# A change to a kernel

A Trainium2 kernel in raw Bass. Each change is traced through the code before it is run; then its result is given, and at the end why.

## The inputs

From the reference program:

~~~python
kernel_name = 'mk_hybrid_d1_jaxref_r8_b0eea7'
~~~

The reference program's inputs, by name, type and shape:

~~~text
L0_attn_a_x: float32 [4, 1024, 128]
L0_attn_a_Wv: float32 [128, 256]
L0_attn_a_bv: float32 [256]
L0_attn_a_Wg: float32 [128, 256]
L0_attn_a_bg: float32 [256]
L0_attn_a_Win: float32 [128, 128]
L0_attn_a_bin_: float32 [128]
L0_attn_a_Wout: float32 [256, 128]
L0_attn_a_bout: float32 [128]
L0_attn_a_g_qq: float32 [128]
L0_attn_a_b_qq: float32 [128]
L0_attn_a_g_qk: float32 [128]
L0_attn_a_b_qk: float32 [128]
L0_attn_a_g_lq: float32 [128]
L0_attn_a_b_lq: float32 [128]
L0_attn_a_g_lk: float32 [128]
L0_attn_a_b_lk: float32 [128]
L0_attn_b_q_w: float32 [16, 64, 128]
L0_attn_b_q_b: float32 [16, 1, 64]
L0_attn_b_k_w: float32 [16, 64, 128]
L0_attn_b_k_b: float32 [16, 1, 64]
L0_attn_b_v_w: float32 [16, 64, 128]
L0_attn_b_v_b: float32 [16, 1, 64]
L0_attn_b_l_w: float32 [128, 1024]
L0_attn_b_l_b: float32 [1, 128]
L0_ffn_Wr: float32 [128, 8]
L0_ffn_W1: float32 [8, 128, 512]
L0_ffn_b1: float32 [8, 512]
L0_ffn_W2: float32 [8, 512, 128]
L0_ffn_b2: float32 [8, 128]
~~~

## The kernel

This version passes the check below. Parts that the changes do not touch are left out, as marked.

~~~python
from contextlib import ExitStack
import concourse.bass as bass
from concourse import mybir
F32 = mybir.dt.float32
F32R = mybir.dt.float32r
BF16 = mybir.dt.bfloat16
U32 = mybir.dt.uint32
I32 = mybir.dt.int32
ALU = mybir.AluOpType
ACT = mybir.ActivationFunctionType
X_AXIS = mybir.AxisListType.X
P = 128
B = 4
S = 1024
T = S // P
HALF = 512
GROUP = 32
INNER = 256
EH = INNER // P
E = 8
CAP = int(S / E * 1.25)
HID = 512
HC = HID // P
SLOTS = E * CAP
ST = SLOTS // P
HEADS = 16
HD = 64
PAIRS = HEADS // 2
EPS = 1e-5
NEWTON = 3
SKIPPED = float(4 * B * SLOTS)
WQ, WK, WV, BQ, BK, BV, WCOLS = 0, P, 2 * P, 3 * P, 3 * P + 1, 3 * P + 2, 4 * P + 2
def bass_hybrid(nc, x, wv, bv, wg, win, wout, bout, cols_a, wr, w1, b1, w2, b2, wqkv, bqk, bvv, wl, bl, out):
    with ExitStack() as keep:
        def sb(name, shape, dt=F32, stack=keep):
            return stack.enter_context(nc.sbuf_tensor(name, shape, dt))
        def sem(name):
            return keep.enter_context(nc.semaphore(name))
        bank = keep.enter_context(nc.psum_tensor("bank", [P, 8, HALF], F32))
        xres = sb("xres", [P, B * T, P])
        xhat = sb("xhat", [P, T, P])
        xhat_r = sb("xhat_r", [P, T, P])
        xT = sb("xT", [P, S])
        xT_r = sb("xT_r", [P, S])
        ident = sb("ident", [P, P])
        stats = sb("stats", [P, 2 * T, 6])
# ... lines 47 to 57 left out
        before = sb("before", [P, P], BF16)
        ones = sb("ones", [P, P], BF16)
        rev = sb("rev", [P, E])
        rowbase = sb("rowbase", [P, B, E])
        bl_sb = sb("bl_sb", [P, P])
        bout_sb = sb("bout_sb", [P, P])
        xslots = nc.dram_tensor("xslots", [B * SLOTS, P], F32, kind="Internal").ap()
        yslots = nc.dram_tensor("yslots", [B * SLOTS, P], F32, kind="Internal").ap()
        load_x0 = sem("load_x0")
        load_x = sem("load_x")
        load_a = sem("load_a")
        load_f = sem("load_f")
        load_c = sem("load_c")
        consts = sem("consts")
        pool_step = sem("pool_step")
        dve_step = sem("dve_step")
        zeroed = sem("zeroed")
        ln_xhat = sem("ln_xhat")
        ln_tr = sem("ln_tr")
        ln_xT = sem("ln_xT")
        a_xproj, a_gproj, a_vproj, a_lktr = sem("a_xproj"), sem("a_gproj"), sem("a_vproj"), sem("a_lktr")
        a_sq, a_sl, a_kv, a_o, a_out = sem("a_sq"), sem("a_sl"), sem("a_kv"), sem("a_o"), sem("a_out")
        a_xs, a_gs, a_v, a_lkt, a_usq = sem("a_xs"), sem("a_gs"), sem("a_v"), sem("a_lkt"), sem("a_usq")
        a_feat, a_vbias, a_u, a_at = sem("a_feat"), sem("a_vbias"), sem("a_u"), sem("a_at")
# ... lines 82 to 86 left out
        c_stage = [sem("c_stage0"), sem("c_stage1")]
        c_proj, c_hi, c_pev, c_dup = (sem(n) for n in ("c_proj", "c_hi", "c_pev", "c_dup"))
        c_qk, c_max, c_exp, c_vs, c_av = (sem(n) for n in ("c_qk", "c_max", "c_exp", "c_vs", "c_av"))
        c_ctx, c_out, c_res = sem("c_ctx"), sem("c_out"), sem("c_res")
        stored = sem("stored")
        scaled = sem("scaled")
        waits = sem("waits")
        def hold(engine, s, value):
            engine.wait_ge(s, value)
            engine.sem_inc(waits, 1)
# ... lines 97 to 99 left out
            def wait(self):
                self.engine.wait_ge(self.sem, self.n)
            def done(self, ins):
                self.n = self.n + 1
                ins.then_inc(self.sem, 1)
            def then(self, ins):
                self.done(ins)
                self.wait()
        per_row = {
            ln_xhat: T, ln_tr: T, ln_xT: 2,
            a_xproj: 2, a_gproj: 4, a_vproj: T, a_lktr: T, a_sq: T, a_sl: T, a_kv: T - 1, a_o: 2 * T, a_out: T,
            a_xs: 2, a_gs: 4, a_v: 4, a_lkt: 2, a_usq: 2, a_feat: 4, a_vbias: 4, a_u: 2, a_at: 2, a_state: T - 1,
            a_gated: 4, a_res: 2,
# ... lines 113 to 115 left out
            c_qk: 2 * T * PAIRS, c_max: 2 * T * PAIRS, c_exp: 2 * T * PAIRS, c_vs: T * PAIRS, c_av: T * PAIRS,
            c_ctx: 2 * PAIRS, c_out: 2 * PAIRS, c_res: 2 * PAIRS,
        }
        def norms_vector(v, step, norms, m=None):
            def row_tile(b, t):
                return xres[:, bass.ds(b * T + t, 1), :].rearrange("p a c -> p (a c)")
            w = len(norms) * T
            for i, (n, b, xh) in enumerate(norms):
                for t in range(T):
                    step.done(nc.vector.bn_stats(stats[:, i * T + t, :], row_tile(b, t)))
            hold(v, dve_step, step.n)
            for t in range(w):
                ins = nc.vector.bn_aggr(meanvar[:, t, :], stats[:, t, :])
            step.then(ins)
            y, z = rstd[:, 0:w], newton[:, 0:w]
            step.then(nc.vector.tensor_scalar(varp[:, 0:w], meanvar[:, 0:w, 1], EPS, None, ALU.add))
            step.done(nc.vector.tensor_scalar(half_var[:, 0:w], varp[:, 0:w], -0.5, None, ALU.mult))
            step.then(nc.vector.tensor_scalar(z.bitcast(I32), varp[:, 0:w].bitcast(I32), 1, None, ALU.arith_shift_right))
            step.then(nc.vector.tensor_tensor(y.bitcast(I32), magic[:, 0:w], z.bitcast(I32), ALU.subtract))
            for _ in range(NEWTON):
                step.then(nc.vector.tensor_tensor(z, y, y, ALU.mult))
                step.then(nc.vector.tensor_tensor(z, z, half_var[:, 0:w], ALU.mult))
                step.then(nc.vector.scalar_tensor_tensor(out=y, in0=z, scalar=1.5, in1=y, op0=ALU.add, op1=ALU.mult))
            if m is not None:
                hold(v, f_ld, 16 * m)
            for i, (n, b, xh) in enumerate(norms):
                if not (isinstance(n, int) and n == 1):
                    v.wait_ge(ln_tr, (n - 1) * T)
                for t in range(T):
                    c = i * T + t
                    nc.vector.tensor_scalar(xh[:, t, :], row_tile(b, t), meanvar[:, c, 0:1], rstd[:, c:c + 1],
                                            ALU.subtract, ALU.mult).then_inc(ln_xhat, 1)
        def bias_vector(v, step, n, b, bias):
            xb = xres[:, bass.ds(b * T, T), :]
            v.wait_ge(ln_xhat, (n + 1) * T)
            step.done(nc.vector.tensor_tensor(xb, xb, bias[:].unsqueeze(1).to_broadcast([P, T, P]), ALU.add))
        def ln_tensor(pe, n, xh, bk):
            for t in range(T):
                pe.wait_ge(ln_xhat, n * T + t + 1)
                nc.tensor.transpose(bank[:, bk + t // 4, (t % 4) * P:(t % 4 + 1) * P], xh[:, t, :], ident[:]).then_inc(ln_tr, 1)
        def ln_scalar(a, n, dst, bk):
            for h in range(2):
                a.wait_ge(ln_tr, n * T + 4 * (h + 1))
                nc.scalar.activation(dst[:, h * HALF:(h + 1) * HALF], bank[:, bk + h, :], ACT.Copy).then_inc(ln_xT, 1)
        def cols(i, n=P):
            return slice(i * n, (i + 1) * n)
# ... lines 162 to 180 left out
        hT = sb("hT", [P, 2, HC, CAP], stack=stage_f)
        yT = sb("yT", [P, SLOTS], stack=stage_f)
        yg = sb("yg", [P, 2, T, P], stack=stage_f)
        LN_ROUTE, LN_MAIN = 0, 5
        TR = [(2, 0, 4), (3, 4, 8), (4, 8, ST)]
        def over_e(t):
            return t.unsqueeze(2).to_broadcast([P, T, E])
# ... lines 188 to 247 left out
            def beside(e):
                if e == 3:
                    positions(pe, m)
# ... lines 251 to 253 left out
        def probs_scalar(a, m):
            a.wait_ge(f_sub, m + 1)
            nc.scalar.activation(ex[:], lg[:], ACT.Exp).then_inc(f_exp, 1)
        def behind_scalar(a, m, n, with_experts):
            def beside(e):
                if e == 3:
                    ln_scalar(a, n, xT_r, LN_ROUTE)
                if e == 5:
                    probs_scalar(a, m)
            if with_experts:
                experts_scalar(a, m - 1, beside)
            else:
                for e in (3, 5):
                    beside(e)
            ln_scalar(a, n + 1, xT, LN_MAIN)
        def last_behind_scalar(a, m, n):
            ln_scalar(a, n, xT_r, LN_ROUTE)
            probs_scalar(a, m)
            experts_scalar(a, m - 1, lambda e: None)
# ... lines 273 to 336 left out
        ROUTE_STEPS = 4 + 5 + 1 + 5 + 3 + 4 + 3
        def norm_steps(rows):
            return rows * T + 5 + 3 * NEWTON
# ... lines 340 to 371 left out
        def load_slots(sp, m, b):
            hold(sp, f_st, 16 * m)
            hold(sp, f_sc, 256 * m)
            sp.dma_start(slots_sb[:], xslots[bass.ds(b * SLOTS, SLOTS), :].rearrange("(i p) c -> p i c", p=P)).then_inc(f_ld, 16)
        def store_slots(sp, m, b):
            hold(sp, f_ys, 3 * (m + 1))
            sp.dma_start(yslots[bass.ds(b * SLOTS, SLOTS), :].rearrange("(i p) c -> p i c", p=P), slots_sb[:]).then_inc(f_st, 16)
        stage_a = ExitStack()
        wv_sb = sb("wv_sb", [P, INNER], stack=stage_a)
        wg_sb = sb("wg_sb", [P, INNER], stack=stage_a)
        win_sb = sb("win_sb", [P, P], stack=stage_a)
        wout_sb = sb("wout_sb", [P, EH, P], stack=stage_a)
        bv_sb = sb("bv_sb", [P, INNER], stack=stage_a)
        ca = sb("ca", [P, 11], stack=stage_a)
        m_quad = sb("m_quad", [P, P], stack=stage_a)
        m_lin = sb("m_lin", [P, P], stack=stage_a)
        base = sb("base", [P, S], stack=stage_a)
        qqT, qkT, lqT, lkT = (sb(n, [P, S], stack=stage_a) for n in ("qqT", "qkT", "lqT", "lkT"))
        gateT = sb("gateT", [P, EH, S], stack=stage_a)
        vpre = sb("vpre", [P, T, INNER], stack=stage_a)
        vact = sb("vact", [P, T, INNER], stack=stage_a)
        lk = sb("lk", [P, T, P], stack=stage_a)
        relu_m = sb("relu_m", [P, S], stack=stage_a)
        relu_sq = sb("relu_sq", [P, S], stack=stage_a)
        lin_m = sb("lin_m", [P, S], stack=stage_a)
        attnT = sb("attnT", [P, S], stack=stage_a)
        state = sb("state", [P, T, INNER], stack=stage_a)
        gatedT = sb("gatedT", [P, EH, S], stack=stage_a)
        KV_BANK = [2, 2, 3, 3, 4, 4, 5]
        def a_tensor(pe, r, n):
            if not (isinstance(r, int) and r <= 2):
                pe.wait_ge(f_ys, 3 * (r - 1))
            for h in range(2):
                pe.wait_ge(ln_xT, 2 * n + h + 1)
                nc.tensor.matmul(bank[:, 2 + h, :], win_sb[:], xT[:, cols(h, HALF)], start=True, stop=True).then_inc(a_xproj, 1)
            pe.wait_ge(ln_xT, 2 * n + 2)
            for e in range(EH):
                for h in range(2):
                    nc.tensor.matmul(bank[:, 4 + 2 * e + h, :], wg_sb[:, cols(e)], xT[:, cols(h, HALF)],
                                     start=True, stop=True).then_inc(a_gproj, 1)
            pe.wait_ge(f_idx, r)
            for t in range(T):
                if t == 4:
                    pe.wait_ge(a_xs, 2 * r + 2)
                nc.tensor.matmul(bank[:, t // 2, cols(t % 2, INNER)], xT[:, cols(t)], wv_sb[:],
                                 start=True, stop=True).then_inc(a_vproj, 1)
            pe.wait_ge(a_gs, 4 * r + 2)
            pe.wait_ge(a_feat, 4 * r + 1)
            for t in range(T):
# ... lines 421 to 446 left out
            pe.wait_ge(a_gated, 4 * r + 4)
            for t in range(T):
                for e in range(EH):
                    ins = nc.tensor.matmul(bank[:, 2 + t // 4, cols(t % 4)], gatedT[:, e, cols(t)], wout_sb[:, e, :],
                                           start=(e == 0), stop=(e == EH - 1))
                ins.then_inc(a_out, 1)
            pe.wait_ge(a_res, 2 * r + 2)
        def a_scalar(a, r):
            for h in range(2):
                a.wait_ge(a_xproj, 2 * r + h + 1)
                nc.scalar.activation(base[:, cols(h, HALF)], bank[:, 2 + h, :], ACT.Silu, bias=ca[:, 2:3]).then_inc(a_xs, 1)
            for e in range(EH):
                for h in range(2):
                    a.wait_ge(a_gproj, 4 * r + 2 * e + h + 1)
                    nc.scalar.activation(gateT[:, e, cols(h, HALF)], bank[:, 4 + 2 * e + h, :], ACT.Silu,
                                         bias=ca[:, e:e + 1]).then_inc(a_gs, 1)
            for k in range(4):
                a.wait_ge(a_vbias, 4 * r + k + 1)
                nc.scalar.activation(vact[:, 2 * k:2 * k + 2, :], vpre[:, 2 * k:2 * k + 2, :], ACT.Silu).then_inc(a_v, 1)
            for h in range(2):
                a.wait_ge(a_lktr, T * r + 4 * (h + 1))
                nc.scalar.activation(lk[:, 4 * h:4 * h + 4, :], bank[:, 4 + h, :].rearrange("p (t c) -> p t c", c=P),
                                     ACT.Copy).then_inc(a_lkt, 1)
            for h in range(2):
                a.wait_ge(a_u, 2 * r + h + 1)
                nc.scalar.activation(relu_sq[:, cols(h, HALF)], relu_m[:, cols(h, HALF)], ACT.Square).then_inc(a_usq, 1)
        def a_vector(v, step, r, n, b):
            bias_vector(v, step, n, b, bout_sb)
            v.wait_ge(a_xs, 2 * r + 2)
            for dst, c in ((lkT, 9), (qkT, 5), (qqT, 3), (lqT, 7)):
                nc.vector.tensor_scalar(dst[:], base[:], ca[:, c:c + 1], ca[:, c + 1:c + 2], ALU.mult, ALU.add).then_inc(a_feat, 1)
            for k in range(4):
                v.wait_ge(a_vproj, T * r + 2 * (k + 1))
                nc.vector.tensor_tensor(vpre[:, 2 * k:2 * k + 2, :], bank[:, k, :].rearrange("p (t c) -> p t c", c=INNER),
                                        bv_sb[:].unsqueeze(1).to_broadcast([P, 2, INNER]), ALU.add).then_inc(a_vbias, 1)
            for h in range(2):
                v.wait_ge(a_sq, T * r + 4 * (h + 1))
# ... lines 484 to 487 left out
            for h in range(2):
                v.wait_ge(a_sl, T * r + 4 * (h + 1))
                step.done(nc.vector.tensor_tensor(
                    lin_m[:, cols(h, HALF)].rearrange("p (t c) -> p t c", c=P),
                    bank[:, h, :].rearrange("p (t c) -> p t c", c=P),
                    m_lin[:].unsqueeze(1).to_broadcast([P, 4, P]), ALU.mult))
            step.wait()
            for h in range(2):
                v.wait_ge(a_usq, 2 * r + h + 1)
                nc.vector.tensor_tensor(attnT[:, cols(h, HALF)], relu_sq[:, cols(h, HALF)], lin_m[:, cols(h, HALF)],
                                        ALU.add).then_inc(a_at, 1)
            for t in range(1, T):
                v.wait_ge(a_kv, 7 * r + min(t + t % 2, T - 1))
# ... lines 501 to 506 left out
            for e in range(EH):
                for h in range(2):
                    v.wait_ge(a_o, 2 * T * r + T * e + 4 * (h + 1))
                    nc.vector.tensor_tensor(gatedT[:, e, cols(h, HALF)], bank[:, (6 if e == 0 else 0) + h, :],
                                            gateT[:, e, cols(h, HALF)], ALU.mult).then_inc(a_gated, 1)
            for h in range(2):
                v.wait_ge(a_out, T * r + 4 * (h + 1))
                xr = xres[:, bass.ds(b * T + 4 * h, 4), :]
                nc.vector.tensor_tensor(xr, bank[:, 2 + h, :].rearrange("p (t c) -> p t c", c=P), xr, ALU.add).then_inc(a_res, 1)
            hold(v, a_res, 2 * r + 2)
        stage_a.close()
        stage_c = ExitStack()
        wall = sb("wall", [P, PAIRS, WCOLS], stack=stage_c)
        wl_sb = sb("wl_sb", [P, PAIRS, P], stack=stage_c)
        ws = [sb(f"ws{i}", [P, WCOLS], stack=stage_c) for i in range(2)]
        qst = [[sb(f"q{i}{h}", [P, 2, S], F32R, stack=stage_c) for h in range(2)] for i in range(2)]
        kst = [[sb(f"k{i}{h}", [P, S], F32R, stack=stage_c) for h in range(2)] for i in range(2)]
        vst = [sb(f"v{i}", [P, T, P], stack=stage_c) for i in range(2)]
# ... lines 525 to 530 left out
        SC = [(0, 1), (2, 3)]
        CX = (4, 5)
        PJ = (6, 7)
        FIRST_PJ = (7, 2, 3, 4, 6, 5)
        SPAN = 2 * T
        def rows(h):
            return slice(h * HD, (h + 1) * HD)
        def project(pe, par, pi, k, bk):
            w = ws[par]
            if k == 0:
                pe.wait_ge(c_stage[par], 8 * (pi - par + 2))
            if k < 4:
                ins = nc.tensor.matmul(bank[:, bk, :], w[:, (WQ if k < 2 else WK):(WQ if k < 2 else WK) + P],
                                       xT[:, cols(k % 2, HALF)], start=True, stop=True)
            else:
                for t in range(4):
                    ins = nc.tensor.matmul(bank[:, bk, cols(t)], xT[:, cols(4 * (k - 4) + t)], w[:, WV:WV + P],
                                           start=True, stop=True)
            ins.then_inc(c_proj, 1)
        def out_tensor(pe, pi, pair_row, n, last):
            if n == 0:
                pe.wait_ge(c_ctx, 2 * (pi + 1))
# ... lines 553 to 566 left out
        def proj_hi(a, par, pr_i, k, bk):
            w = ws[par]
            a.wait_ge(c_proj, 6 * pr_i + k + 1)
            for h in range(2):
                r = rows(h)
                dst = qst[par][h][r, 0, cols(k % 2, HALF)] if k < 2 else kst[par][h][r, cols(k % 2, HALF)]
                bias = w[r, BQ:BQ + 1] if k < 2 else w[r, BK:BK + 1]
                nc.scalar.activation(dst, bank[r, bk, :], ACT.Identity, bias=bias).then_inc(c_hi, 1)
        def proj_lo(v, par, pr_i, k, bk):
            w = ws[par]
            if k >= 4:
                v.wait_ge(c_proj, 6 * pr_i + k + 1)
                nc.vector.tensor_tensor(vst[par][:, 4 * (k - 4):4 * (k - 3), :],
                                        bank[:, bk, :].rearrange("p (t c) -> p t c", c=P),
                                        w[:, BV:BV + P].unsqueeze(1).to_broadcast([P, 4, P]), ALU.add).then_inc(c_pev, 1)
                return
            for h in range(2):
                r, o = rows(h), rows(1 - h)
                v.wait_ge(c_hi, 8 * pr_i + 2 * k + h + 1)
                if k < 2:
                    hi, lo = qst[par][h][r, 0, cols(k, HALF)], qst[par][h][r, 1, cols(k, HALF)]
                    bias = w[r, BQ:BQ + 1]
                else:
                    hi, lo = kst[par][h][r, cols(k - 2, HALF)], kst[par][h][o, cols(k - 2, HALF)]
                    bias = w[r, BK:BK + 1]
                ins = nc.vector.scalar_tensor_tensor(out=lo, in0=bank[r, bk, :], scalar=bias, in1=hi.bitcast(F32),
                                                     op0=ALU.add, op1=ALU.subtract)
            ins.then_inc(c_pev, 1)
        def q_copy(sp, par, pr_i):
            hold(sp, c_pev, 6 * pr_i + 2)
# ... lines 597 to 600 left out
        def scores(pe, par, j, g, first=False):
# ... lines 602 to 620 left out
        def score_max(v, g, s):
            for h in range(2):
                v.wait_ge(c_qk, 2 * g + h + 1)
                nc.vector.tensor_reduce(nmx[:, 2 * s + h:2 * s + h + 1], bank[:, SC[h][0]:SC[h][0] + 2, :],
                                        mybir.AxisListType.XY, ALU.max, negate=True).then_inc(c_max, 1)
# ... lines 626 to 674 left out
        def c_body_vector(v, step, g0, pair0, b, first, last, m=None, b_comb=None):
# ... lines 676 to 689 left out
        MIDDLE = PAIRS // 2 - 2
        def c_tensor(pe, r, n):
            pe.wait_ge(ln_xT, 2 * n + 2)
            pe.wait_ge(f_ys, 3 * (r + B - 1))
            g0, p0 = PAIRS * T * r, PAIRS * r
            for k in range(6):
                project(pe, 0, p0, k, FIRST_PJ[k])
            pe.wait_ge(c_dup, 32 * (p0 + 1))
            pe.wait_ge(c_pev, 6 * p0 + 4)
            scores(pe, 0, 0, g0, first=True)
            pe.wait_ge(c_pev, 6 * p0 + 6)
# ... lines 701 to 718 left out
            ctx_evac(a, p0 + PAIRS - 1)
        def c_vector(v, step, r, n, b, b_comb):
            g0, p0 = PAIRS * T * r, PAIRS * r
            for k in range(6):
                proj_lo(v, 0, p0, k, FIRST_PJ[k])
            score_max(v, g0, 0)
            bias_vector(v, step, n, b, bl_sb)
# ... lines 726 to 737 left out
            hold(v, c_res, 2 * (p0 + PAIRS))
        def stage_pair(sp, pi, pair_row, par):
            hold(sp, c_pev, 6 * (pi - 1))
            sp.dma_start(ws[par][:], wall[:, bass.ds(pair_row, 1), :].rearrange("p a c -> p (a c)")).then_inc(c_stage[par], 16)
        def c_sync(sp, r, pair_loads, last):
            p0 = PAIRS * r
            q_copy(sp, 0, p0)
# ... lines 745 to 755 left out
        ITER_A = [0, 1]
        @block.sync
        def _(sp):
            xv = x.rearrange("(t p) c -> p t c", p=P)
            sp.dma_start(xres[:, 0:T, :], xv[:, 0:T, :]).then_inc(load_x0, 16)
            for dst, src in ((win_sb, win), (ca, cols_a), (wg_sb, wg), (wv_sb, wv)):
                sp.dma_start(dst[:], src).then_inc(load_a, 16)
            sp.dma_start(bout_sb[:], bout.partition_broadcast(P)).then_inc(load_a, 16)
            sp.dma_start(bv_sb[:], bv.partition_broadcast(P)).then_inc(load_a, 16)
            sp.dma_start(wout_sb[:], wout.rearrange("(e p) c -> p e c", p=P)).then_inc(load_a, 16)
            sp.dma_start(xres[:, T:, :], xv[:, T:, :]).then_inc(load_x, 16)
            sp.dma_start(wr_sb[:], wr).then_inc(load_f, 16)
            sp.dma_start(bl_sb[:], bl.partition_broadcast(P)).then_inc(load_f, 16)
            sp.dma_start(b1_sb[:], b1).then_inc(load_f, 16)
            sp.dma_start(b2_sb[:], b2).then_inc(load_f, 16)
            sp.wait_ge(zeroed, ZEROED)
            sp.dma_start(w1_sb[:], w1.rearrange("e p h -> p e h")).then_inc(load_f, 16)
            sp.dma_start(w2_sb[:], w2.rearrange("e (c p) n -> p e c n", p=P)).then_inc(load_f, 16)
            load_slots(sp, 1, 0)
            store_slots(sp, 1, 0)
            with sp.Fori(2, B) as b:
                load_slots(sp, b, b - 1)
                store_slots(sp, b, b - 1)
            sp.wait_ge(a_res, 2 * (B + 1))
            sp.dma_start(wall[:, :, 0:3 * P], wqkv).then_inc(load_c, 16)
            sp.dma_start(wall[:, :, BQ:BQ + 2], bqk).then_inc(load_c, 16)
            sp.dma_start(wall[:, :, BV:BV + P], bvv.partition_broadcast(P)).then_inc(load_c, 16)
            sp.dma_start(wl_sb[:], wl).then_inc(load_c, 16)
            sp.wait_ge(scaled, 1)
            for par in range(2):
                stage_pair(sp, PAIRS + par, par, par)
            with sp.Fori(0, B - 1) as b:
                c_sync(sp, b + 1, lambda: load_slots(sp, B + b, (b + B - 1) % B), False)
                store_slots(sp, B + b, (b + B - 1) % B)
            c_sync(sp, B, lambda: load_slots(sp, 2 * B - 1, B - 2), True)
            store_slots(sp, 2 * B - 1, B - 2)
            load_slots(sp, 2 * B, B - 1)
            for b in range(B):
                if b == B - 2:
                    store_slots(sp, 2 * B, B - 1)
                sp.wait_ge(f_comb, 2 * T * (B + b + 2))
                sp.dma_start(out[b * S:(b + 1) * S, :].rearrange("(t p) c -> p t c", p=P),
                             xres[:, b * T:(b + 1) * T, :]).then_inc(stored, 16)
            sp.wait_ge(stored, 16 * B)
# ... lines 800 to 846 left out
        def _(a):
            a.wait_ge(consts, 1)
            a.wait_ge(load_a, 112)
            ln_scalar(a, 1, xT, LN_MAIN)
            for k in ITER_A:
                a_scalar(a, k + 1)
                if k == 1:
                    a.wait_ge(load_f, 96)
                behind_scalar(a, k + 1, 2 * k + 2, k > 0)
            with a.Fori(2, B) as b:
                a_scalar(a, b + 1)
                behind_scalar(a, b + 1, 2 * b + 2, True)
            with a.Fori(0, B - 1) as b:
                c_scalar(a, b + 1)
                behind_scalar(a, B + b + 1, 2 * (B + b) + 2, True)
            c_scalar(a, B)
            last_behind_scalar(a, 2 * B, 4 * B)
            experts_scalar(a, 2 * B, lambda e: None)
        @block.vector
        def _(v):
            v.wait_ge(consts, 1)
            v.wait_ge(load_x0, 16)
            v.wait_ge(load_a, 112)
            step = Steps(v, dve_step)
            norms_vector(v, step, [(1, 0, xhat)])
            for k in ITER_A:
                a_vector(v, step, k + 1, 2 * k + 1, k)
                if k == 0:
                    v.wait_ge(load_x, 16)
                    v.wait_ge(zeroed, ZEROED)
                norms_vector(v, step, [(2 * k + 2, k, xhat_r), (2 * k + 3, k + 1, xhat)], k + 1)
                route_vector(v, step, k + 1, k)
            begin, per = step.n, norm_steps(2) + 3 + ROUTE_STEPS + 1
            with v.Fori(2, B) as b:
                step.n = begin + (b - 2) * per
                a_vector(v, step, b + 1, 2 * b + 1, b)
                combine_vector(v, step, b - 1, b - 2)
                norms_vector(v, step, [(2 * b + 2, b, xhat_r), (2 * b + 3, (b + 1) % B, xhat)], b + 1)
                route_vector(v, step, b + 1, b)
            step.n = begin + (B - 2) * per
            v.wait_ge(load_c, 64)
            step.done(nc.vector.tensor_scalar(wall[:, :, WQ:WQ + P], wall[:, :, WQ:WQ + P], HD ** -0.5, None, ALU.mult))
            nc.vector.tensor_scalar(wall[:, :, BQ:BQ + 1], wall[:, :, BQ:BQ + 1], HD ** -0.5, None, ALU.mult).then_inc(scaled, 1)
            begin, per = step.n, norm_steps(2) + 1 + PAIRS * T + ROUTE_STEPS + 1
            with v.Fori(0, B - 1) as b:
                step.n = begin + b * per
                c_vector(v, step, b + 1, 2 * (B + b) + 1, b, (b + 2) % B)
                norms_vector(v, step, [(2 * (B + b) + 2, b, xhat_r), (2 * (B + b) + 3, b + 1, xhat)], B + b + 1)
                route_vector(v, step, B + b + 1, b)
            step.n = begin + (B - 1) * per
            c_vector(v, step, B, 4 * B - 1, B - 1, 1)
            norms_vector(v, step, [(4 * B, B - 1, xhat_r)], 2 * B)
            route_vector(v, step, 2 * B, B - 1)
            combine_vector(v, step, 2 * B - 1, B - 2)
            combine_vector(v, step, 2 * B, B - 1)
        @block.tensor
        def _(pe):
            pe.wait_ge(consts, 1)
            pe.wait_ge(load_a, 112)
            ln_tensor(pe, 1, xhat, LN_MAIN)
            for k in ITER_A:
                a_tensor(pe, k + 1, 2 * k + 1)
                if k == 0:
                    pe.wait_ge(load_f, 96)
                behind_tensor(pe, k + 1, 2 * k + 2, k > 0)
            with pe.Fori(2, B) as b:
                a_tensor(pe, b + 1, 2 * b + 1)
                behind_tensor(pe, b + 1, 2 * b + 2, True)
            with pe.Fori(0, B - 1) as b:
                c_tensor(pe, b + 1, 2 * (B + b) + 1)
                behind_tensor(pe, B + b + 1, 2 * (B + b) + 2, True)
            c_tensor(pe, B, 4 * B - 1)
            last_behind_tensor(pe, 2 * B, 4 * B)
            experts_tensor(pe, 2 * B, lambda e: None)
ZEROED = 2 * 16 * (B * ST // T)
def kernel(**inputs):
# ... lines 923 to 929 left out
    cols_a = np.stack([*attn("bg").reshape(EH, P), attn("bin_")] +
                      [attn(n) for n in ("g_qq", "b_qq", "g_qk", "b_qk", "g_lq", "b_lq", "g_lk", "b_lk")], axis=1)
    wqkv = np.stack([get(f"attn_b_{c}_w").reshape(PAIRS, P, P).transpose(2, 0, 1) for c in "qkv"], axis=2).reshape(P, PAIRS, 3 * P)
    bqk = np.stack([get(f"attn_b_{c}_b").reshape(PAIRS, P).T for c in "qk"], axis=2)
# ... lines 934 to 942 left out
    args = {n: nc.dram_tensor("in_" + n, a.shape, mybir.dt.from_np(a.dtype), kind="ExternalInput").ap() for n, a in arrays.items()}
    result = nc.dram_tensor("out_x", (B * S, P), F32, kind="ExternalOutput").ap()
# ... lines 945 to 948 left out
~~~

## The check

Each version is built for the chip and then run in the instruction-level simulator with its race detector on. The run must end, and the outputs must be finite and agree with the reference within bounds. A version can fail by a data race, a semaphore race, a deadlock, NaN or inf, wrong values, a read of memory that it has not written, or a refusal by the build. The simulator fills memory that was never written with NaN and refuses most reads of bytes that still belong to an earlier tile.

## Change 1, to the kernel above

~~~diff
--- before.py
+++ after.py
@@ -29,7 +29,7 @@
 EPS = 1e-5
 NEWTON = 3
 SKIPPED = float(4 * B * SLOTS)
-WQ, WK, WV, BQ, BK, BV, WCOLS = 0, P, 2 * P, 3 * P, 3 * P + 1, 3 * P + 2, 4 * P + 2
+WQ, WK, WV, LO, BQ, BK, BV, WCOLS = 0, P, 2 * P, 3 * P, 6 * P, 6 * P + 1, 6 * P + 2, 7 * P + 2
 def bass_hybrid(nc, x, wv, bv, wg, win, wout, bout, cols_a, wr, w1, b1, w2, b2, wqkv, bqk, bvv, wl, bl, out):
     with ExitStack() as keep:
         def sb(name, shape, dt=F32, stack=keep):
@@ -40,7 +40,8 @@
         xres = sb("xres", [P, B * T, P])
         xhat = sb("xhat", [P, T, P])
         xhat_r = sb("xhat_r", [P, T, P])
-        xT = sb("xT", [P, S])
+        xT_hi = sb("xT_hi", [P, S], F32R)
+        xT_lo = sb("xT_lo", [P, S], F32R)
         xT_r = sb("xT_r", [P, S])
         ident = sb("ident", [P, P])
         stats = sb("stats", [P, 2 * T, 6])
@@ -61,13 +62,18 @@
         rowbase = sb("rowbase", [P, B, E])
         bl_sb = sb("bl_sb", [P, P])
         bout_sb = sb("bout_sb", [P, P])
+        wl_sb = sb("wl_sb", [P, PAIRS, P])
         xslots = nc.dram_tensor("xslots", [B * SLOTS, P], F32, kind="Internal").ap()
+        wpairs = nc.dram_tensor("wpairs", [PAIRS * P, WCOLS], F32, kind="Internal").ap()
         yslots = nc.dram_tensor("yslots", [B * SLOTS, P], F32, kind="Internal").ap()
         load_x0 = sem("load_x0")
         load_x = sem("load_x")
         load_a = sem("load_a")
         load_f = sem("load_f")
-        load_c = sem("load_c")
+        load_w = [sem("load_w0"), sem("load_w1")]
+        a_split = sem("a_split")
+        w_split = sem("w_split")
+        w_stored = sem("w_stored")
         consts = sem("consts")
         pool_step = sem("pool_step")
         dve_step = sem("dve_step")
@@ -75,6 +81,7 @@
         ln_xhat = sem("ln_xhat")
         ln_tr = sem("ln_tr")
         ln_xT = sem("ln_xT")
+        ln_lo = sem("ln_lo")
         a_xproj, a_gproj, a_vproj, a_lktr = sem("a_xproj"), sem("a_gproj"), sem("a_vproj"), sem("a_lktr")
         a_sq, a_sl, a_kv, a_o, a_out = sem("a_sq"), sem("a_sl"), sem("a_kv"), sem("a_o"), sem("a_out")
         a_xs, a_gs, a_v, a_lkt, a_usq = sem("a_xs"), sem("a_gs"), sem("a_v"), sem("a_lkt"), sem("a_usq")
@@ -89,7 +96,6 @@
         c_qk, c_max, c_exp, c_vs, c_av = (sem(n) for n in ("c_qk", "c_max", "c_exp", "c_vs", "c_av"))
         c_ctx, c_out, c_res = sem("c_ctx"), sem("c_out"), sem("c_res")
         stored = sem("stored")
-        scaled = sem("scaled")
         waits = sem("waits")
         def hold(engine, s, value):
             engine.wait_ge(s, value)
@@ -106,7 +112,7 @@
                 self.done(ins)
                 self.wait()
         per_row = {
-            ln_xhat: T, ln_tr: T, ln_xT: 2,
+            ln_xhat: T, ln_tr: T, ln_xT: 2, ln_lo: 2,
             a_xproj: 2, a_gproj: 4, a_vproj: T, a_lktr: T, a_sq: T, a_sl: T, a_kv: T - 1, a_o: 2 * T, a_out: T,
             a_xs: 2, a_gs: 4, a_v: 4, a_lkt: 2, a_usq: 2, a_feat: 4, a_vbias: 4, a_u: 2, a_at: 2, a_state: T - 1,
             a_gated: 4, a_res: 2,
@@ -116,6 +122,7 @@
             c_qk: 2 * T * PAIRS, c_max: 2 * T * PAIRS, c_exp: 2 * T * PAIRS, c_vs: T * PAIRS, c_av: T * PAIRS,
             c_ctx: 2 * PAIRS, c_out: 2 * PAIRS, c_res: 2 * PAIRS,
         }
+        LN_ROUTE, LN_MAIN = 0, 5
         def norms_vector(v, step, norms, m=None):
             def row_tile(b, t):
                 return xres[:, bass.ds(b * T + t, 1), :].rearrange("p a c -> p (a c)")
@@ -149,6 +156,12 @@
             xb = xres[:, bass.ds(b * T, T), :]
             v.wait_ge(ln_xhat, (n + 1) * T)
             step.done(nc.vector.tensor_tensor(xb, xb, bias[:].unsqueeze(1).to_broadcast([P, T, P]), ALU.add))
+        def xT_lo_vector(v, n):
+            for h in range(2):
+                v.wait_ge(ln_xT, 2 * n + h + 1)
+                c = slice(h * HALF, (h + 1) * HALF)
+                nc.vector.tensor_tensor(xT_lo[:, c], bank[:, LN_MAIN + h, :], xT_hi[:, c].bitcast(F32),
+                                        ALU.subtract).then_inc(ln_lo, 1)
         def ln_tensor(pe, n, xh, bk):
             for t in range(T):
                 pe.wait_ge(ln_xhat, n * T + t + 1)
@@ -181,7 +194,6 @@
         hT = sb("hT", [P, 2, HC, CAP], stack=stage_f)
         yT = sb("yT", [P, SLOTS], stack=stage_f)
         yg = sb("yg", [P, 2, T, P], stack=stage_f)
-        LN_ROUTE, LN_MAIN = 0, 5
         TR = [(2, 0, 4), (3, 4, 8), (4, 8, ST)]
         def over_e(t):
             return t.unsqueeze(2).to_broadcast([P, T, E])
@@ -265,7 +277,7 @@
             else:
                 for e in (3, 5):
                     beside(e)
-            ln_scalar(a, n + 1, xT, LN_MAIN)
+            ln_scalar(a, n + 1, xT_hi, LN_MAIN)
         def last_behind_scalar(a, m, n):
             ln_scalar(a, n, xT_r, LN_ROUTE)
             probs_scalar(a, m)
@@ -377,9 +389,11 @@
             hold(sp, f_ys, 3 * (m + 1))
             sp.dma_start(yslots[bass.ds(b * SLOTS, SLOTS), :].rearrange("(i p) c -> p i c", p=P), slots_sb[:]).then_inc(f_st, 16)
         stage_a = ExitStack()
-        wv_sb = sb("wv_sb", [P, INNER], stack=stage_a)
-        wg_sb = sb("wg_sb", [P, INNER], stack=stage_a)
-        win_sb = sb("win_sb", [P, P], stack=stage_a)
+        wa_sb = sb("wa_sb", [P, P + 2 * INNER], stack=stage_a)
+        wa_hi, wa_lo = (sb(n, [P, P + 2 * INNER], F32R, stack=stage_a) for n in ("wa_hi", "wa_lo"))
+        WG, WVA = P, P + INNER
+        w_raw = [sb(f"w_raw{i}", [P, 3 * P], stack=stage_a) for i in range(2)]
+        w_parts = [sb(f"w_parts{i}", [P, WCOLS], F32R, stack=stage_a) for i in range(2)]
         wout_sb = sb("wout_sb", [P, EH, P], stack=stage_a)
         bv_sb = sb("bv_sb", [P, INNER], stack=stage_a)
         ca = sb("ca", [P, 11], stack=stage_a)
@@ -388,33 +402,37 @@
         base = sb("base", [P, S], stack=stage_a)
         qqT, qkT, lqT, lkT = (sb(n, [P, S], stack=stage_a) for n in ("qqT", "qkT", "lqT", "lkT"))
         gateT = sb("gateT", [P, EH, S], stack=stage_a)
-        vpre = sb("vpre", [P, T, INNER], stack=stage_a)
         vact = sb("vact", [P, T, INNER], stack=stage_a)
         lk = sb("lk", [P, T, P], stack=stage_a)
         relu_m = sb("relu_m", [P, S], stack=stage_a)
-        relu_sq = sb("relu_sq", [P, S], stack=stage_a)
-        lin_m = sb("lin_m", [P, S], stack=stage_a)
         attnT = sb("attnT", [P, S], stack=stage_a)
         state = sb("state", [P, T, INNER], stack=stage_a)
-        gatedT = sb("gatedT", [P, EH, S], stack=stage_a)
         KV_BANK = [2, 2, 3, 3, 4, 4, 5]
         def a_tensor(pe, r, n):
             if not (isinstance(r, int) and r <= 2):
                 pe.wait_ge(f_ys, 3 * (r - 1))
             for h in range(2):
                 pe.wait_ge(ln_xT, 2 * n + h + 1)
-                nc.tensor.matmul(bank[:, 2 + h, :], win_sb[:], xT[:, cols(h, HALF)], start=True, stop=True).then_inc(a_xproj, 1)
-            pe.wait_ge(ln_xT, 2 * n + 2)
+                x_hi, x_lo, o = xT_hi[:, cols(h, HALF)], xT_lo[:, cols(h, HALF)], bank[:, 2 + h, :]
+                nc.tensor.matmul(o, wa_hi[:, 0:P], x_hi, start=True, stop=False)
+                nc.tensor.matmul(o, wa_lo[:, 0:P], x_hi, start=False, stop=False)
+                pe.wait_ge(ln_lo, n + h + 2)
+                nc.tensor.matmul(o, wa_hi[:, 0:P], x_lo, start=False, stop=True).then_inc(a_xproj, 1)
             for e in range(EH):
+                c = slice(WG + e * P, WG + (e + 1) * P)
                 for h in range(2):
-                    nc.tensor.matmul(bank[:, 4 + 2 * e + h, :], wg_sb[:, cols(e)], xT[:, cols(h, HALF)],
-                                     start=True, stop=True).then_inc(a_gproj, 1)
+                    x_hi, x_lo, o = xT_hi[:, cols(h, HALF)], xT_lo[:, cols(h, HALF)], bank[:, 4 + 2 * e + h, :]
+                    nc.tensor.matmul(o, wa_hi[:, c], x_hi, start=True, stop=False)
+                    nc.tensor.matmul(o, wa_lo[:, c], x_hi, start=False, stop=False)
+                    nc.tensor.matmul(o, wa_hi[:, c], x_lo, start=False, stop=True).then_inc(a_gproj, 1)
             pe.wait_ge(f_idx, r)
             for t in range(T):
                 if t == 4:
                     pe.wait_ge(a_xs, 2 * r + 2)
-                nc.tensor.matmul(bank[:, t // 2, cols(t % 2, INNER)], xT[:, cols(t)], wv_sb[:],
-                                 start=True, stop=True).then_inc(a_vproj, 1)
+                x_hi, x_lo, o = xT_hi[:, cols(t)], xT_lo[:, cols(t)], bank[:, t // 2, cols(t % 2, INNER)]
+                nc.tensor.matmul(o, x_hi, wa_hi[:, WVA:], start=True, stop=False)
+                nc.tensor.matmul(o, x_hi, wa_lo[:, WVA:], start=False, stop=False)
+                nc.tensor.matmul(o, x_lo, wa_hi[:, WVA:], start=False, stop=True).then_inc(a_vproj, 1)
             pe.wait_ge(a_gs, 4 * r + 2)
             pe.wait_ge(a_feat, 4 * r + 1)
             for t in range(T):
@@ -447,7 +465,7 @@
             pe.wait_ge(a_gated, 4 * r + 4)
             for t in range(T):
                 for e in range(EH):
-                    ins = nc.tensor.matmul(bank[:, 2 + t // 4, cols(t % 4)], gatedT[:, e, cols(t)], wout_sb[:, e, :],
+                    ins = nc.tensor.matmul(bank[:, 2 + t // 4, cols(t % 4)], gateT[:, e, cols(t)], wout_sb[:, e, :],
                                            start=(e == 0), stop=(e == EH - 1))
                 ins.then_inc(a_out, 1)
             pe.wait_ge(a_res, 2 * r + 2)
@@ -462,22 +480,44 @@
                                          bias=ca[:, e:e + 1]).then_inc(a_gs, 1)
             for k in range(4):
                 a.wait_ge(a_vbias, 4 * r + k + 1)
-                nc.scalar.activation(vact[:, 2 * k:2 * k + 2, :], vpre[:, 2 * k:2 * k + 2, :], ACT.Silu).then_inc(a_v, 1)
+                nc.scalar.activation(vact[:, 2 * k:2 * k + 2, :], vact[:, 2 * k:2 * k + 2, :], ACT.Silu).then_inc(a_v, 1)
             for h in range(2):
                 a.wait_ge(a_lktr, T * r + 4 * (h + 1))
                 nc.scalar.activation(lk[:, 4 * h:4 * h + 4, :], bank[:, 4 + h, :].rearrange("p (t c) -> p t c", c=P),
                                      ACT.Copy).then_inc(a_lkt, 1)
             for h in range(2):
                 a.wait_ge(a_u, 2 * r + h + 1)
-                nc.scalar.activation(relu_sq[:, cols(h, HALF)], relu_m[:, cols(h, HALF)], ACT.Square).then_inc(a_usq, 1)
+                nc.scalar.activation(relu_m[:, cols(h, HALF)], relu_m[:, cols(h, HALF)], ACT.Square).then_inc(a_usq, 1)
+        def split_vector(v, step, b):
+            for i in range(2):
+                v.wait_ge(load_w[i], 48 * (b + 1))
+                hi, lo = w_parts[i][:, 0:LO], w_parts[i][:, LO:2 * LO]
+                bq = w_parts[i][:, BQ:BQ + 1].bitcast(F32)
+                step.done(nc.vector.tensor_scalar(w_raw[i][:, WQ:WQ + P], w_raw[i][:, WQ:WQ + P], HD ** -0.5, None, ALU.mult))
+                step.then(nc.vector.tensor_scalar(bq, bq, HD ** -0.5, None, ALU.mult))
+                step.then(nc.vector.tensor_copy(hi, w_raw[i][:]))
+                nc.vector.tensor_tensor(lo, w_raw[i][:], hi.bitcast(F32), ALU.subtract).then_inc(w_split, 1)
+        def split_loads(sp, b):
+            for i in range(2):
+                biases, pair = w_parts[i][:, BQ:].bitcast(F32), 2 * b + i
+                sp.dma_start(w_raw[i][:], wqkv[:, pair, :]).then_inc(load_w[i], 16)
+                sp.dma_start(biases[:, 0:2], bqk[:, pair, :]).then_inc(load_w[i], 16)
+                sp.dma_start(biases[:, 2:], bvv[pair, :].partition_broadcast(P)).then_inc(load_w[i], 16)
+        def split_stores(sp, b):
+            for i in range(2):
+                pair = 2 * b + i
+                sp.wait_ge(w_split, pair + 1)
+                sp.dma_start(wpairs[pair * P:(pair + 1) * P, :], w_parts[i][:].bitcast(F32)).then_inc(w_stored, 16)
         def a_vector(v, step, r, n, b):
+            xT_lo_vector(v, n)
             bias_vector(v, step, n, b, bout_sb)
+            split_vector(v, step, b)
             v.wait_ge(a_xs, 2 * r + 2)
             for dst, c in ((lkT, 9), (qkT, 5), (qqT, 3), (lqT, 7)):
                 nc.vector.tensor_scalar(dst[:], base[:], ca[:, c:c + 1], ca[:, c + 1:c + 2], ALU.mult, ALU.add).then_inc(a_feat, 1)
             for k in range(4):
                 v.wait_ge(a_vproj, T * r + 2 * (k + 1))
-                nc.vector.tensor_tensor(vpre[:, 2 * k:2 * k + 2, :], bank[:, k, :].rearrange("p (t c) -> p t c", c=INNER),
+                nc.vector.tensor_tensor(vact[:, 2 * k:2 * k + 2, :], bank[:, k, :].rearrange("p (t c) -> p t c", c=INNER),
                                         bv_sb[:].unsqueeze(1).to_broadcast([P, 2, INNER]), ALU.add).then_inc(a_vbias, 1)
             for h in range(2):
                 v.wait_ge(a_sq, T * r + 4 * (h + 1))
@@ -488,13 +528,13 @@
             for h in range(2):
                 v.wait_ge(a_sl, T * r + 4 * (h + 1))
                 step.done(nc.vector.tensor_tensor(
-                    lin_m[:, cols(h, HALF)].rearrange("p (t c) -> p t c", c=P),
+                    attnT[:, cols(h, HALF)].rearrange("p (t c) -> p t c", c=P),
                     bank[:, h, :].rearrange("p (t c) -> p t c", c=P),
                     m_lin[:].unsqueeze(1).to_broadcast([P, 4, P]), ALU.mult))
             step.wait()
             for h in range(2):
                 v.wait_ge(a_usq, 2 * r + h + 1)
-                nc.vector.tensor_tensor(attnT[:, cols(h, HALF)], relu_sq[:, cols(h, HALF)], lin_m[:, cols(h, HALF)],
+                nc.vector.tensor_tensor(attnT[:, cols(h, HALF)], relu_m[:, cols(h, HALF)], attnT[:, cols(h, HALF)],
                                         ALU.add).then_inc(a_at, 1)
             for t in range(1, T):
                 v.wait_ge(a_kv, 7 * r + min(t + t % 2, T - 1))
@@ -507,7 +547,7 @@
             for e in range(EH):
                 for h in range(2):
                     v.wait_ge(a_o, 2 * T * r + T * e + 4 * (h + 1))
-                    nc.vector.tensor_tensor(gatedT[:, e, cols(h, HALF)], bank[:, (6 if e == 0 else 0) + h, :],
+                    nc.vector.tensor_tensor(gateT[:, e, cols(h, HALF)], bank[:, (6 if e == 0 else 0) + h, :],
                                             gateT[:, e, cols(h, HALF)], ALU.mult).then_inc(a_gated, 1)
             for h in range(2):
                 v.wait_ge(a_out, T * r + 4 * (h + 1))
@@ -516,9 +556,7 @@
             hold(v, a_res, 2 * r + 2)
         stage_a.close()
         stage_c = ExitStack()
-        wall = sb("wall", [P, PAIRS, WCOLS], stack=stage_c)
-        wl_sb = sb("wl_sb", [P, PAIRS, P], stack=stage_c)
-        ws = [sb(f"ws{i}", [P, WCOLS], stack=stage_c) for i in range(2)]
+        ws = [sb(f"ws{i}", [P, WCOLS], F32R, stack=stage_c) for i in range(2)]
         qst = [[sb(f"q{i}{h}", [P, 2, S], F32R, stack=stage_c) for h in range(2)] for i in range(2)]
         kst = [[sb(f"k{i}{h}", [P, S], F32R, stack=stage_c) for h in range(2)] for i in range(2)]
         vst = [sb(f"v{i}", [P, T, P], stack=stage_c) for i in range(2)]
@@ -535,17 +573,23 @@
         SPAN = 2 * T
         def rows(h):
             return slice(h * HD, (h + 1) * HD)
-        def project(pe, par, pi, k, bk):
+        def project(pe, par, pi, k, bk, n=None):
             w = ws[par]
             if k == 0:
                 pe.wait_ge(c_stage[par], 8 * (pi - par + 2))
             if k < 4:
-                ins = nc.tensor.matmul(bank[:, bk, :], w[:, (WQ if k < 2 else WK):(WQ if k < 2 else WK) + P],
-                                       xT[:, cols(k % 2, HALF)], start=True, stop=True)
+                c, x_hi, x_lo = WQ if k < 2 else WK, xT_hi[:, cols(k % 2, HALF)], xT_lo[:, cols(k % 2, HALF)]
+                nc.tensor.matmul(bank[:, bk, :], w[:, c:c + P], x_hi, start=True, stop=False)
+                nc.tensor.matmul(bank[:, bk, :], w[:, LO + c:LO + c + P], x_hi, start=False, stop=False)
+                if n is not None and k < 2:
+                    pe.wait_ge(ln_lo, n + k + 2)
+                ins = nc.tensor.matmul(bank[:, bk, :], w[:, c:c + P], x_lo, start=False, stop=True)
             else:
                 for t in range(4):
-                    ins = nc.tensor.matmul(bank[:, bk, cols(t)], xT[:, cols(4 * (k - 4) + t)], w[:, WV:WV + P],
-                                           start=True, stop=True)
+                    x_hi, x_lo = xT_hi[:, cols(4 * (k - 4) + t)], xT_lo[:, cols(4 * (k - 4) + t)]
+                    nc.tensor.matmul(bank[:, bk, cols(t)], x_hi, w[:, WV:WV + P], start=True, stop=False)
+                    nc.tensor.matmul(bank[:, bk, cols(t)], x_hi, w[:, LO + WV:LO + WV + P], start=False, stop=False)
+                    ins = nc.tensor.matmul(bank[:, bk, cols(t)], x_lo, w[:, WV:WV + P], start=False, stop=True)
             ins.then_inc(c_proj, 1)
         def out_tensor(pe, pi, pair_row, n, last):
             if n == 0:
@@ -570,7 +614,7 @@
             for h in range(2):
                 r = rows(h)
                 dst = qst[par][h][r, 0, cols(k % 2, HALF)] if k < 2 else kst[par][h][r, cols(k % 2, HALF)]
-                bias = w[r, BQ:BQ + 1] if k < 2 else w[r, BK:BK + 1]
+                bias = (w[r, BQ:BQ + 1] if k < 2 else w[r, BK:BK + 1]).bitcast(F32)
                 nc.scalar.activation(dst, bank[r, bk, :], ACT.Identity, bias=bias).then_inc(c_hi, 1)
         def proj_lo(v, par, pr_i, k, bk):
             w = ws[par]
@@ -578,17 +622,17 @@
                 v.wait_ge(c_proj, 6 * pr_i + k + 1)
                 nc.vector.tensor_tensor(vst[par][:, 4 * (k - 4):4 * (k - 3), :],
                                         bank[:, bk, :].rearrange("p (t c) -> p t c", c=P),
-                                        w[:, BV:BV + P].unsqueeze(1).to_broadcast([P, 4, P]), ALU.add).then_inc(c_pev, 1)
+                                        w[:, BV:BV + P].bitcast(F32).unsqueeze(1).to_broadcast([P, 4, P]), ALU.add).then_inc(c_pev, 1)
                 return
             for h in range(2):
                 r, o = rows(h), rows(1 - h)
                 v.wait_ge(c_hi, 8 * pr_i + 2 * k + h + 1)
                 if k < 2:
                     hi, lo = qst[par][h][r, 0, cols(k, HALF)], qst[par][h][r, 1, cols(k, HALF)]
-                    bias = w[r, BQ:BQ + 1]
+                    bias = w[r, BQ:BQ + 1].bitcast(F32)
                 else:
                     hi, lo = kst[par][h][r, cols(k - 2, HALF)], kst[par][h][o, cols(k - 2, HALF)]
-                    bias = w[r, BK:BK + 1]
+                    bias = w[r, BK:BK + 1].bitcast(F32)
                 ins = nc.vector.scalar_tensor_tensor(out=lo, in0=bank[r, bk, :], scalar=bias, in1=hi.bitcast(F32),
                                                      op0=ALU.add, op1=ALU.subtract)
             ins.then_inc(c_pev, 1)
@@ -693,7 +737,7 @@
             pe.wait_ge(f_ys, 3 * (r + B - 1))
             g0, p0 = PAIRS * T * r, PAIRS * r
             for k in range(6):
-                project(pe, 0, p0, k, FIRST_PJ[k])
+                project(pe, 0, p0, k, FIRST_PJ[k], n)
             pe.wait_ge(c_dup, 32 * (p0 + 1))
             pe.wait_ge(c_pev, 6 * p0 + 4)
             scores(pe, 0, 0, g0, first=True)
@@ -719,6 +763,7 @@
             ctx_evac(a, p0 + PAIRS - 1)
         def c_vector(v, step, r, n, b, b_comb):
             g0, p0 = PAIRS * T * r, PAIRS * r
+            xT_lo_vector(v, n)
             for k in range(6):
                 proj_lo(v, 0, p0, k, FIRST_PJ[k])
             score_max(v, g0, 0)
@@ -738,7 +783,7 @@
             hold(v, c_res, 2 * (p0 + PAIRS))
         def stage_pair(sp, pi, pair_row, par):
             hold(sp, c_pev, 6 * (pi - 1))
-            sp.dma_start(ws[par][:], wall[:, bass.ds(pair_row, 1), :].rearrange("p a c -> p (a c)")).then_inc(c_stage[par], 16)
+            sp.dma_start(ws[par][:].bitcast(F32), wpairs[bass.ds(pair_row * P, P), :]).then_inc(c_stage[par], 16)
         def c_sync(sp, r, pair_loads, last):
             p0 = PAIRS * r
             q_copy(sp, 0, p0)
@@ -758,30 +803,31 @@
         def _(sp):
             xv = x.rearrange("(t p) c -> p t c", p=P)
             sp.dma_start(xres[:, 0:T, :], xv[:, 0:T, :]).then_inc(load_x0, 16)
-            for dst, src in ((win_sb, win), (ca, cols_a), (wg_sb, wg), (wv_sb, wv)):
-                sp.dma_start(dst[:], src).then_inc(load_a, 16)
+            for dst, src in ((wa_sb[:, 0:P], win), (wa_sb[:, WG:WVA], wg), (wa_sb[:, WVA:], wv), (ca[:], cols_a)):
+                sp.dma_start(dst, src).then_inc(load_a, 16)
             sp.dma_start(bout_sb[:], bout.partition_broadcast(P)).then_inc(load_a, 16)
             sp.dma_start(bv_sb[:], bv.partition_broadcast(P)).then_inc(load_a, 16)
             sp.dma_start(wout_sb[:], wout.rearrange("(e p) c -> p e c", p=P)).then_inc(load_a, 16)
             sp.dma_start(xres[:, T:, :], xv[:, T:, :]).then_inc(load_x, 16)
+            split_loads(sp, 0)
             sp.dma_start(wr_sb[:], wr).then_inc(load_f, 16)
             sp.dma_start(bl_sb[:], bl.partition_broadcast(P)).then_inc(load_f, 16)
             sp.dma_start(b1_sb[:], b1).then_inc(load_f, 16)
             sp.dma_start(b2_sb[:], b2).then_inc(load_f, 16)
+            sp.dma_start(wl_sb[:], wl).then_inc(load_f, 16)
             sp.wait_ge(zeroed, ZEROED)
             sp.dma_start(w1_sb[:], w1.rearrange("e p h -> p e h")).then_inc(load_f, 16)
             sp.dma_start(w2_sb[:], w2.rearrange("e (c p) n -> p e c n", p=P)).then_inc(load_f, 16)
-            load_slots(sp, 1, 0)
-            store_slots(sp, 1, 0)
-            with sp.Fori(2, B) as b:
-                load_slots(sp, b, b - 1)
-                store_slots(sp, b, b - 1)
+            for b in range(B):
+                split_stores(sp, b)
+                if b < B - 1:
+                    sp.wait_ge(w_stored, 32 * (b + 1))
+                    split_loads(sp, b + 1)
+                if b > 0:
+                    load_slots(sp, b, b - 1)
+                    store_slots(sp, b, b - 1)
             sp.wait_ge(a_res, 2 * (B + 1))
-            sp.dma_start(wall[:, :, 0:3 * P], wqkv).then_inc(load_c, 16)
-            sp.dma_start(wall[:, :, BQ:BQ + 2], bqk).then_inc(load_c, 16)
-            sp.dma_start(wall[:, :, BV:BV + P], bvv.partition_broadcast(P)).then_inc(load_c, 16)
-            sp.dma_start(wl_sb[:], wl).then_inc(load_c, 16)
-            sp.wait_ge(scaled, 1)
+            sp.wait_ge(w_stored, 16 * PAIRS)
             for par in range(2):
                 stage_pair(sp, PAIRS + par, par, par)
             with sp.Fori(0, B - 1) as b:
@@ -847,11 +893,11 @@
         def _(a):
             a.wait_ge(consts, 1)
             a.wait_ge(load_a, 112)
-            ln_scalar(a, 1, xT, LN_MAIN)
+            ln_scalar(a, 1, xT_hi, LN_MAIN)
             for k in ITER_A:
                 a_scalar(a, k + 1)
                 if k == 1:
-                    a.wait_ge(load_f, 96)
+                    a.wait_ge(load_f, 112)
                 behind_scalar(a, k + 1, 2 * k + 2, k > 0)
             with a.Fori(2, B) as b:
                 a_scalar(a, b + 1)
@@ -869,6 +915,8 @@
             v.wait_ge(load_a, 112)
             step = Steps(v, dve_step)
             norms_vector(v, step, [(1, 0, xhat)])
+            step.then(nc.vector.tensor_copy(wa_hi[:], wa_sb[:]))
+            nc.vector.tensor_tensor(wa_lo[:], wa_sb[:], wa_hi[:].bitcast(F32), ALU.subtract).then_inc(a_split, 1)
             for k in ITER_A:
                 a_vector(v, step, k + 1, 2 * k + 1, k)
                 if k == 0:
@@ -876,7 +924,7 @@
                     v.wait_ge(zeroed, ZEROED)
                 norms_vector(v, step, [(2 * k + 2, k, xhat_r), (2 * k + 3, k + 1, xhat)], k + 1)
                 route_vector(v, step, k + 1, k)
-            begin, per = step.n, norm_steps(2) + 3 + ROUTE_STEPS + 1
+            begin, per = step.n, norm_steps(2) + 3 + 6 + ROUTE_STEPS + 1
             with v.Fori(2, B) as b:
                 step.n = begin + (b - 2) * per
                 a_vector(v, step, b + 1, 2 * b + 1, b)
@@ -884,9 +932,6 @@
                 norms_vector(v, step, [(2 * b + 2, b, xhat_r), (2 * b + 3, (b + 1) % B, xhat)], b + 1)
                 route_vector(v, step, b + 1, b)
             step.n = begin + (B - 2) * per
-            v.wait_ge(load_c, 64)
-            step.done(nc.vector.tensor_scalar(wall[:, :, WQ:WQ + P], wall[:, :, WQ:WQ + P], HD ** -0.5, None, ALU.mult))
-            nc.vector.tensor_scalar(wall[:, :, BQ:BQ + 1], wall[:, :, BQ:BQ + 1], HD ** -0.5, None, ALU.mult).then_inc(scaled, 1)
             begin, per = step.n, norm_steps(2) + 1 + PAIRS * T + ROUTE_STEPS + 1
             with v.Fori(0, B - 1) as b:
                 step.n = begin + b * per
@@ -904,10 +949,11 @@
             pe.wait_ge(consts, 1)
             pe.wait_ge(load_a, 112)
             ln_tensor(pe, 1, xhat, LN_MAIN)
+            pe.wait_ge(a_split, 1)
             for k in ITER_A:
                 a_tensor(pe, k + 1, 2 * k + 1)
                 if k == 0:
-                    pe.wait_ge(load_f, 96)
+                    pe.wait_ge(load_f, 112)
                 behind_tensor(pe, k + 1, 2 * k + 2, k > 0)
             with pe.Fori(2, B) as b:
                 a_tensor(pe, b + 1, 2 * b + 1)
~~~

### Trace

1. Diff hunks in order.
   - Constants: LO=384, BQ=768, BK=769, BV=770, WCOLS=898.
   - `xT` becomes `xT_hi`/`xT_lo` (F32R). `wl_sb` becomes persistent. DRAM `wpairs` [1024, 898] is new.
   - Semaphores: `load_c` and `scaled` go; `load_w[2]`, `a_split`, `w_split`, `w_stored`, `ln_lo` come, with `ln_lo: 2` in `per_row`.
   - `LN_MAIN` moves up. `xT_lo_vector` reads banks 5 and 6.
   - Stage a: `wa_sb`, `wa_hi`, `wa_lo`, `w_raw`, `w_parts` are added; `vpre`, `relu_sq`, `lin_m`, `gatedT` are folded into in-place buffers.
   - `a_tensor` and `project` use three matmuls per product.
   - `split_vector`, `split_loads`, `split_stores` are new. `wall` is removed and `ws` becomes F32R.
   - Sync stream: the slot loop is unrolled. `load_f` totals 112. Step counts gain 6.

2. Space. Stage a: `wa_sb` equals the three buffers it replaces (640 floats). Added: 5120 for hi/lo, 3072 for `w_raw`, 7184 for `w_parts`, so 15376 bytes. Removed: 8192+4096+4096+8192 = 24576. Persistent growth is `xT_lo` 4096 plus `wl_sb` 4096. Net for stage a is -1008 bytes. Stage c loses `wall` 16448 and `wl_sb` 4096 and gains 3072 in `ws`; it shrinks by more than the persistent growth.

3. `ln_lo` counting. The first wait on `ln_xT` in use is 2·1+1=3, so row 0 of `per_row` is already credited; the crediting lines are left out, but `ln_xhat` (first wait 9) needs the same. `ln_lo` starts at 2. `xT_lo_vector` runs at n=1,3,5,7 in stage a and 9,11,13,15 in stage c, adding 2 each. Before the call at n the value is n+1; after half h it is n+h+2. `pe.wait_ge(ln_lo, n + h + 2)`: n=1 gives 3 and 4, n=9 gives 11 and 12, n=15 gives 17 and 18. They match.

4. Are banks 5 and 6 overwritten while VectorE still reads them? In `a_tensor` the x projection writes banks 2 and 3 and waits `ln_lo` n+3 at h=1 before `wg` work writes 4,5,6,7. In `c_tensor`, FIRST_PJ puts k=0 in bank 7 and k=1 in bank 2, and both wait; bank 6 comes at k=4, bank 5 at k=5. ScalarE reads bank 5+h before `ln_xT`, and VectorE waits that half, so the two never share a bank then. The Trainium skill's PSUM page makes any two engines on one bank and quadrant a collision, and these waits keep them apart. Lines of `behind_tensor`, its main transposes included, are left out.

5. xT hazards across rows. The next `xT_hi` write needs `ln_tr`, from PE transposes waiting `ln_xhat`, which VectorE raises after its reads. The next `xT_lo` write waits `ln_xT`, which follows PE transposes issued after every matmul of the previous row. The skill's TensorE page says matmuls start and complete in program order. Half coverage: `project` k=0 reads half 0, k=1 half 1; k≥2 comes after both waits. Later pairs pass no n and follow the same row's waits.

6. Accumulation groups. In each bank a group runs start, middle, stop without another group opening in between: for t=0 and t=1 of the v projection, bank 0 columns 0:256 close before 256:512 start. The second start clears bits, not data. `project` k≥4 is the same with four groups of 128 columns. All operands are F32R on both sides, at most 512 columns, PSUM F32.

7. Who writes the weights? `wa_sb` gets win, wg, wv; with `ca`, `bout`, `bv`, `wout` that is 7 loads, 112, which VectorE awaits. `wa_hi` is copied with `step.then`, `wa_lo` raises `a_split`, and PE waits it before `a_tensor`.

8. `split_vector`, b=0: `load_w[i]` ≥ 48 after three loads on that semaphore. Scale of `w_raw` and of `bq` are covered by the second's `then`; the copy to hi waits; lo raises `w_split`. Three steps per buffer, six per row, and `per` gains 6. b=3 waits 192, four batches of 48. The columns 0:384, 384:768, 768:770, 770:898 cover all 898, so the store reads nothing unwritten.

9. Is `w_raw`/`w_parts` overwritten early? Sync waits `w_split` 2b+1 and 2b+2, stores, then `w_stored` ≥ 32(b+1) before `split_loads(sp, b + 1)`. No later store is in flight when that wait is posted, so only the full counts meet it. After b=3 the value is 128 = 16·PAIRS, awaited before `stage_pair`. The DRAM write to read of `wpairs` is ordered.

10. Does DMA meet a cast? Stores use `w_parts[i][:].bitcast(F32)` and staging uses `ws[par][:].bitcast(F32)`, F32 to F32, so the HWDGE no-cast rule holds. The hi and lo bytes were written as F32R by VectorE beforehand. Bias columns are read through bitcast everywhere printed.

11. Can the unrolled sync loop block itself? Iteration b=1: `split_stores` needs VectorE's `a_vector` for row 1. That needs `ln_xT` from row 0's `behind_scalar`, which has no experts. Then load 1, and store 1 at `f_ys` 6 from experts 1 behind row 1. Iteration b=2: `a_vector` row 2 needs `ln_xT` after experts 1, whose load is already issued. VectorE's `hold(v, f_ld, 16 * m)` comes after the split in the same row. b=3 repeats it with experts 2 and load 2. No cycle closes. Inside VectorE, the old row already waited `a_xs`, which depends on `ln_xT`, so the new wait adds no dependency on printed lines.

12. In-place reuse. `vact`: VectorE writes after this row's `a_vproj`, and PE's reads of the previous row precede it in order. ScalarE's Silu waits `a_vbias`. `attnT` as linear product: written after `a_sl`, `step.wait()` precedes the in-place add, and PE waits `a_at`. `relu_m`: squared after `a_u`, read after `a_usq`. `gateT`: read and written at the same slice after `a_o`; next row's ScalarE write needs `a_gproj`, behind the output matmuls on PE.

13. Stage switch. `ws` overlays stage-a memory. Sync waits `a_res` 10 (2+8) and `w_stored` 128; `q`, `k`, `v` writers follow `c_proj`, which follows `c_stage`. Removing `scaled` and `load_c` loses no needed order: `wl_sb` is now counted in `load_f` 112, awaited by PE in row 0. Seven loads give 112. Hidden waiters on `load_f`, if any, are not shown.

14. Weighing. No printed line leaves a new buffer unordered or unwritten; arithmetic is hi·hi + lo·hi + hi·lo, which drops only the lo·lo term. The riskiest new access is VectorE's read of banks 5 and 6 in `xT_lo_vector`, closed by `pe.wait_ge(ln_lo, n + h + 2)` before those banks are rewritten. The forecast is a pass, with the unseen parts of `behind_tensor` as remaining risk.

Verdict before the run: it passes the check (chance of passing: 80 in 100).

### Result

The version passed the check.

## Why change 1 passed

A near version deadlocked:

~~~text
DeadlockException: Deadlock detected!
simulate(): machine quiescent with 64 timeline(s) still parked — deadlock:
  core 0 I-103: parked on SemWait { wait: SyncWait { sync_type: semaphore, id: 152, ant_name: Some("f_ys"), wait_mode: sem_ge_imm, wait_value: Some(6), wait_reg: None }, receive_overhead_ns: 0 }
  core 0 I-3259: parked on SemWait { wait: SyncWait { sync_type: semaphore, id: 126, ant_name: Some("a_xs"), wait_mode: sem_ge_imm, wait_value: Some(6), wait_reg: None }, receive_overhead_ns: 7 }
  core 0 I-513: parked on SemWait { wait: SyncWait { sync_type: semaphore, id: 147, ant_name: Some("f_idx"), wait_mode: sem_ge_imm, wait_value: Some(3), wait_reg: None }, receive_overhead_ns: 8 }
[cut]
~~~

From that version to this one:

~~~diff
--- before.py
+++ after.py
@@ -417,5 +417,5 @@
                 nc.tensor.matmul(o, wa_hi[:, 0:P], x_hi, start=True, stop=False)
                 nc.tensor.matmul(o, wa_lo[:, 0:P], x_hi, start=False, stop=False)
-                pe.wait_ge(ln_lo, 2 * n + h + 1)
+                pe.wait_ge(ln_lo, n + h + 2)
                 nc.tensor.matmul(o, wa_hi[:, 0:P], x_lo, start=False, stop=True).then_inc(a_xproj, 1)
             for e in range(EH):
@@ -583,5 +583,5 @@
                 nc.tensor.matmul(bank[:, bk, :], w[:, LO + c:LO + c + P], x_hi, start=False, stop=False)
                 if n is not None and k < 2:
-                    pe.wait_ge(ln_lo, 2 * n + k + 1)
+                    pe.wait_ge(ln_lo, n + k + 2)
                 ins = nc.tensor.matmul(bank[:, bk, :], w[:, c:c + P], x_lo, start=False, stop=True)
             else:
~~~

The easiest place to break was the new `ln_lo` count. It rises by `ln_lo: 2` per row, while n advances by two per row (1, 3, 5 and so on). From a credit of 2, inferred from other waits such as `a_xproj, 2 * r + h + 1` at r=1, half h at n brings it to n + h + 2, exactly what `pe.wait_ge(ln_lo, n + h + 2)` asks: 3 and 4 at n=1, 5 and 6 at n=3, 17 and 18 at n=15.

The near version asked `2 * n + h + 1`. At n=1 that is also 3 and 4, so its first row ran. At n=3 it asks 7, while VectorE has brought the count only to 6. PE stops before the third matmul, and `a_xproj` and `a_xs` stay short. The message shows I-3259 parked on `a_xs` 6, which is 2·2+2, the wait in row 2's `a_vector`. I-103 on `f_ys` 6 is likely `store_slots` with m=1. I-513 on `f_idx` 3 has no printed counterpart that fits row 2. PE's own parked wait lies in the cut part, so naming it is likely, not shown. The second changed wait, in `project`, would ask 19 at n=9, where VectorE's two halves bring the count only to 12; that failure was not run. The deciding rule comes from the code: a wait repeated each row to cover that row's increments must rise from one row to the next by what its semaphore gains per row.

On a chip. No chip run of this version is shown, and a pass in the simulator leaves that open.

The trace in hindsight. The forecast was right. Step 3 decided it: it counted n+1 before each call and n+h+2 after each half, and tested 3 and 4, 11 and 12, 17 and 18; all recount correctly. Also recounted: the net of -1008 bytes in step 2, six split steps per row in step 8, `w_stored` 128 in step 9, `a_res` 10 and `load_f` 112 in step 13.

Step 3's initial credit rested on left-out lines, as it said; the pass settles it. Steps 4 and 5 leaned on the position of the main transposes in `behind_tensor`, not fully printed, and step 5 also on the later calls of `project`. The pass settles those doubts for the simulator only.

To carry over. When a change adds a semaphore raised on only every other value of an index that another semaphore follows fully, recount the wait formula at the second use as well as the first: here `2 * n + h + 1` and `n + h + 2` agree at n=1 and part at n=3.
